# A change to a kernel

A Trainium2 kernel in Tile for eight cores. Each change is traced through the code before it is run; then its result is given, and at the end why.

## The reference

~~~python
import numpy as np
import jax
import jax.numpy as jnp
def _softmax(x, axis=-1):
    return jax.nn.softmax(x, axis=axis)
def _gelu(x):
    return jax.nn.gelu(x, approximate=True)
def _silu(x):
    return jax.nn.silu(x)
def _sigmoid(x):
    return jax.nn.sigmoid(x)
def _layernorm(x, axis=-1, eps=1e-05):
    m = jnp.mean(x, axis=axis, keepdims=True)
    v = jnp.var(x, axis=axis, keepdims=True)
    return (x - m) / jnp.sqrt(v + eps)
def _scatter_add(tgt, idx, src, axis=0):
    return tgt.at[idx].add(src)
def _segment_sum(src, seg, n):
    return jax.ops.segment_sum(src, seg, n)
kernel_name = 'mk_sandwich_d1_jaxref_r2_cc0a2e'
def setup_float32(seed: int=0):
    np.random.seed(seed)
    _w = jnp.asarray
    def _L0_attn_setup():
        import jax, jax.numpy as jnp
        import numpy as np
        B, S, D = (8, 1024, 512)
        key = jax.random.key(0)
        x = jax.random.normal(key, (B, S, D), dtype=jnp.float32)
        return {'x': x}
    _L0_attn_in = _L0_attn_setup()
    def _L0_ffn_setup():
        import jax, jax.numpy as jnp
        import numpy as np
        NUM_EXPERTS = 8
        TOP_K = 2
        D_MODEL = 512
        EXPERT_CAP = 256
        B, S = (4, 1024)
        key = jax.random.key(0)
        ks = jax.random.split(key, 4)
        scale = 1.0 / np.sqrt(D_MODEL)
        x = jax.random.normal(ks[0], (B, S, D_MODEL), dtype=jnp.float32)
        gate_w = jax.random.normal(ks[1], (D_MODEL, NUM_EXPERTS), dtype=jnp.float32) * scale
        w1 = jax.random.normal(ks[2], (NUM_EXPERTS, D_MODEL, EXPERT_CAP), dtype=jnp.float32) * scale
        b1 = jnp.zeros((NUM_EXPERTS, EXPERT_CAP), dtype=jnp.float32)
        w2 = jax.random.normal(ks[3], (NUM_EXPERTS, EXPERT_CAP, D_MODEL), dtype=jnp.float32) * (1.0 / np.sqrt(EXPERT_CAP))
        b2 = jnp.zeros((NUM_EXPERTS, D_MODEL), dtype=jnp.float32)
        return {'x': x, 'gate_w': gate_w, 'w1': w1, 'b1': b1, 'w2': w2, 'b2': b2}
    _L0_ffn_in = _L0_ffn_setup()
    _d = {'L0_attn_x': _L0_attn_in['x'], 'L0_ffn_gate_w': _L0_ffn_in['gate_w'], 'L0_ffn_w1': _L0_ffn_in['w1'], 'L0_ffn_b1': _L0_ffn_in['b1'], 'L0_ffn_w2': _L0_ffn_in['w2'], 'L0_ffn_b2': _L0_ffn_in['b2']}
    _x0 = _d['L0_attn_x']
    _d['L0_attn_x'] = jax.random.normal(jax.random.fold_in(jax.random.key(0), 1), (8, 1024, 512), dtype=_x0.dtype)
    del _x0
    return _d
def reference_float32(L0_attn_x, L0_ffn_gate_w, L0_ffn_w1, L0_ffn_b1, L0_ffn_w2, L0_ffn_b2):
    def _L0_attn_ref(x):
        import jax, jax.numpy as jnp
        import numpy as np
        B, S, D = (8, 1024, 512)
        scores = jnp.einsum('bid,bjd->bij', x, x)
        attn = jax.nn.softmax(scores, axis=1)
        context = jnp.einsum('bij,bjd->bid', attn, x)
        return context
    def _L0_ffn_ref(x, gate_w, w1, b1, w2, b2):
        import jax, jax.numpy as jnp
        import numpy as np
        NUM_EXPERTS = 8
        TOP_K = 2
        D_MODEL = 512
        EXPERT_CAP = 256
        B, S = (4, 1024)
        Bx, Sx, D = x.shape
        xt = x.reshape(-1, D)
        gates = jax.nn.softmax(xt @ gate_w, axis=-1)
        topk_g, topk_i = jax.lax.top_k(gates, TOP_K)
        tok_w = topk_g.sum(axis=-1)
        sel = (topk_i[:, :, None] == jnp.arange(NUM_EXPERTS)[None, None, :]).any(axis=1)
        h = jax.nn.gelu(jnp.einsum('nd,edh->enh', xt, w1) + b1[:, None, :], approximate=False)
        y = jnp.einsum('enh,ehd->end', h, w2) + b2[:, None, :]
        out = jnp.einsum('end,ne,n->nd', y, sel.astype(x.dtype), tok_w)
        return out.reshape(Bx, Sx, D)
    x = L0_attn_x
    x = x + _layernorm(_L0_attn_ref(_layernorm(x, axis=-1)), axis=-1)
    x = x + _layernorm(_L0_ffn_ref(_layernorm(x, axis=-1), L0_ffn_gate_w, L0_ffn_w1, L0_ffn_b1, L0_ffn_w2, L0_ffn_b2), axis=-1)
    return x
_drawn_inputs = setup_float32
def setup_float32(seed=0):
    import zlib
    import numpy as np
    out = dict(_drawn_inputs(seed))
    spreads = {'L0_ffn_b1': (0.0, 0.1), 'L0_ffn_b2': (0.0, 0.1)}
    factors = {}
    for name, (base, spread) in spreads.items():
        noise = np.random.default_rng([zlib.crc32(name.encode()), seed]).standard_normal(out[name].shape)
        drawn = base * np.exp(spread * noise) if base else spread * noise
        out[name] = jnp.asarray(drawn.astype(out[name].dtype))
    for name, factor in factors.items():
        out[name] = (out[name] * factor).astype(out[name].dtype)
    return out
def setup_inputs():
    return {k: jnp.asarray(v).astype(jnp.bfloat16) for k, v in setup_float32(0).items()}
def reference(**inputs):
    out = reference_float32(**{k: v.astype(jnp.float32) for k, v in inputs.items()})
    return jax.tree.map(lambda v: v.astype(jnp.bfloat16), out)
~~~

## The kernel

This version passes the check below.

~~~python
import math
import concourse.bass as bass
from concourse import mybir
from concourse.libnrt import (
    PhysicalAddress,
    get_dma_mask_from_physical,
    logical_to_physical_core_id,
)
from concourse.masks import make_identity
ACT = mybir.ActivationFunctionType
ALU = mybir.AluOpType
AX = mybir.AxisListType
BF = mybir.dt.bfloat16
F32 = mybir.dt.float32
EPS = 1e-5
def input_shard_spec():
    return {"L0_attn_x": (("core_a", "core_b", "hbm"), None, None)}
def kernel(tc, ins, outs):
    nc = tc.nc
    x, gw = ins["L0_attn_x"], ins["L0_ffn_gate_w"]
    w1, b1, w2, b2 = ins["L0_ffn_w1"], ins["L0_ffn_b1"], ins["L0_ffn_w2"], ins["L0_ffn_b2"]
    out = outs[0]
    V, A, G, T = nc.vector, nc.scalar, nc.gpsimd, nc.tensor
    NT = 8
    with (
        tc.tile_pool(name="const", bufs=1) as cp,
        tc.tile_pool(name="big", bufs=1) as bp,
        tc.tile_pool(name="work", bufs=3) as wp,
        tc.tile_pool(name="small", bufs=8) as sp,
        tc.psum_pool(name="ps2", bufs=2) as ps2,
        tc.psum_pool(name="ps1", bufs=2) as ps1,
    ):
        recv = bp.tile([128, 7, NT, 512], BF, name="recv")
        xs = bp.tile([128, NT, 512], BF, name="xs")
        for t in range(NT):
            nc.sync.dma_start(out=xs[:, t, :], in_=x[0, t * 128:(t + 1) * 128, :])
        w1s = bp.tile([128, 8, 4, 256], BF, name="w1s")
        w2s = bp.tile([128, 8, 2, 512], BF, name="w2s")
        gws = cp.tile([128, 4, 8], BF, name="gws")
        b1s = cp.tile([128, 8, 2], BF, name="b1s")
        b1f = cp.tile([128, 8, 2], F32, name="b1f")
        b2s = cp.tile([8, 512], BF, name="b2s")
        with nc.allow_non_contiguous_dma("small weights"):
            A.dma_start(out=gws[:], in_=gw.rearrange("(k p) e -> p k e", p=128))
            A.dma_start(out=b1s[:], in_=b1.rearrange("e (c p) -> p e c", p=128))
        A.dma_start(out=b2s[:], in_=b2[:, :])
        for e in range(8):
            A.dma_start(out=w1s[:, e], in_=w1[e].rearrange("(k p) h -> p k h", p=128))
            A.dma_start(out=w2s[:, e], in_=w2[e].rearrange("(c p) d -> p c d", p=128))
        V.tensor_copy(b1f[:], b1s[:])
        ident = cp.tile([128, 128], BF, name="ident")
        make_identity(nc, ident[:])
        neg_half = cp.tile([128, 8], F32, name="neg_half")
        G.memset(neg_half[:], -0.5)
        esel = cp.tile([8, 8, 128], BF, name="esel")
        V.tensor_copy(esel[:], ident[0:8, 0:8].unsqueeze(2).to_broadcast([8, 8, 128]))
        def stats(src):
            st = sp.tile([128, 6], F32, name="st")
            mv = sp.tile([128, 2], F32, name="mv")
            V.bn_stats(st[:], src)
            V.bn_aggr(mv[:], st[:])
            return mv
        def rstd_of(var):
            ve = sp.tile([128, 1], F32, name="ve")
            r = sp.tile([128, 1], F32, name="r")
            V.tensor_scalar(ve[:], var, EPS, None, ALU.add)
            G.tensor_tensor(r[:], ve[:], neg_half[:, 0:1], ALU.pow)
            return r
        xnT = bp.tile([128, 4, 1024], BF, name="xnT")
        P = bp.tile([128, NT, 1024], BF, name="P")
        vhi = bp.tile([128, NT, 512], BF, name="vhi")
        vlo = bp.tile([128, NT, 512], BF, name="vlo")
        x1 = bp.tile([128, NT, 512], F32, name="x1")
        xtT, ob = xnT, vhi
        mvs, rs = [], []
        for t in range(NT):
            mv = cp.tile([128, 2], F32, name=f"mv0_{t}")
            st = sp.tile([128, 6], F32, name="st")
            V.bn_stats(st[:], xs[:, t, :])
            V.bn_aggr(mv[:], st[:])
            ve = sp.tile([128, 1], F32, name="ve")
            r = cp.tile([128, 1], F32, name=f"r0_{t}")
            V.tensor_scalar(ve[:], mv[:, 1:2], EPS, None, ALU.add)
            G.tensor_tensor(r[:], ve[:], neg_half[:, 0:1], ALU.pow)
            mvs.append(mv)
            rs.append(r)
            xn = wp.tile([128, 512], BF, name="xn")
            V.tensor_scalar(xn[:], xs[:, t, :], mv[:, 0:1], r[:], ALU.subtract, ALU.mult)
            tp = ps1.tile([128, 4, 128], BF, name="tp")
            for k in range(4):
                T.transpose(tp[:, k, :], xn[:, k * 128:(k + 1) * 128], ident[:])
            A.copy(xnT[:, :, t * 128:(t + 1) * 128], tp[:])
        for j in range(NT):
            s = ps2.tile([128, 1024], F32, name="s")
            for h in range(2):
                for k in range(4):
                    T.matmul(s[:, h * 512:(h + 1) * 512], lhsT=xnT[:, k, j * 128:(j + 1) * 128],
                             rhs=xnT[:, k, h * 512:(h + 1) * 512], start=(k == 0), stop=(k == 3))
            nm = sp.tile([128, 1], F32, name="nm")
            V.reduce_max(nm[:], s[:], axis=AX.X, negate=True)
            sm = sp.tile([128, 1], F32, name="sm")
            A.activation(P[:, j, :], s[:], ACT.Exp, bias=nm[:], accum_out=sm[:])
            a = sp.tile([128, 1], F32, name="a")
            V.reciprocal(a[:], sm[:])
            V.tensor_mul(a[:], a[:], rs[j][:])
            v32 = wp.tile([128, 512], F32, name="v32")
            V.tensor_scalar(v32[:], xs[:, j, :], mvs[j][:, 0:1], a[:], ALU.subtract, ALU.mult)
            V.tensor_copy(vhi[:, j, :], v32[:])
            G.tensor_tensor(vlo[:, j, :], v32[:], vhi[:, j, :], ALU.subtract)
        crs = []
        sels, tws = [], []
        selT = cp.tile([8, 1024], BF, name="selT")
        for i in range(NT):
            c = ps1.tile([128, 512], F32, name="c")
            sl = slice(i * 128, (i + 1) * 128)
            for j in range(NT):
                T.matmul(c[:], lhsT=P[:, j, sl], rhs=vhi[:, j, :], start=(j == 0), stop=False)
            T.matmul(c[:], lhsT=P[:, i, sl], rhs=vlo[:, i, :], start=False, stop=True)
            mv = stats(c[:])
            r = rstd_of(mv[:, 1:2])
            V.scalar_tensor_tensor(x1[:, i, :], c[:], r[:], xs[:, i, :], ALU.mult, ALU.add)
            cr = cp.tile([128, 1], F32, name=f"cr{i}")
            V.tensor_mul(cr[:], mv[:, 0:1], r[:])
            crs.append(cr)
            mv2 = stats(x1[:, i, :])
            r2 = rstd_of(mv2[:, 1:2])
            xt32 = wp.tile([128, 512], F32, name="xt32")
            xth = wp.tile([128, 512], BF, name="xth")
            xtl = wp.tile([128, 512], BF, name="xtl")
            V.tensor_scalar(xt32[:], x1[:, i, :], mv2[:, 0:1], r2[:], ALU.subtract, ALU.mult)
            A.copy(xth[:], xt32[:])
            G.tensor_tensor(xtl[:], xt32[:], xth[:], ALU.subtract)
            tp = ps1.tile([128, 4, 128], BF, name="tp")
            for k in range(4):
                T.transpose(tp[:, k, :], xth[:, k * 128:(k + 1) * 128], ident[:])
            A.copy(xtT[:, :, sl], tp[:])
            tpl = ps1.tile([128, 4, 128], BF, name="tp")
            for k in range(4):
                T.transpose(tpl[:, k, :], xtl[:, k * 128:(k + 1) * 128], ident[:])
            xtlT = wp.tile([128, 4, 128], BF, name="xtlT")
            A.copy(xtlT[:], tpl[:])
            lg = ps1.tile([128, 8], F32, name="c")
            for k in range(4):
                T.matmul(lg[:], lhsT=xtT[:, k, sl], rhs=gws[:, k, :], start=(k == 0), stop=False)
            for k in range(4):
                T.matmul(lg[:], lhsT=xtlT[:, k, :], rhs=gws[:, k, :], start=False, stop=(k == 3))
            lgs = sp.tile([128, 8], F32, name="lgs")
            V.tensor_copy(lgs[:], lg[:])
            mx = sp.tile([128, 8], F32, name="mx")
            V.max(mx[:], lgs[:])
            nm = sp.tile([128, 1], F32, name="nm2")
            V.tensor_scalar(nm[:], mx[:, 0:1], -1.0, None, ALU.mult)
            es = sp.tile([128, 8], F32, name="es")
            se = sp.tile([128, 1], F32, name="se")
            A.activation(es[:], mx[:], ACT.Exp, bias=nm[:], accum_out=se[:])
            V.reciprocal(se[:], se[:])
            tw = cp.tile([128, 1], F32, name=f"tw{i}")
            V.tensor_add(tw[:], es[:, 0:1], es[:, 1:2])
            V.tensor_mul(tw[:], tw[:], se[:])
            tws.append(tw)
            sel = sp.tile([128, 8], BF, name="sel")
            V.tensor_scalar(sel[:], lgs[:], mx[:, 1:2], None, ALU.is_ge)
            tps = ps1.tile([8, 128], BF, name="tp")
            T.transpose(tps[:], sel[:], ident[:])
            V.tensor_copy(selT[:, sl], tps[:])
        hT = P[:].rearrange("p e (c n) -> p e c n", c=2)
        for g in range(2):
            gs = slice(g * 512, (g + 1) * 512)
            for e in range(8):
                sb_ps = ps1.tile([128, 512], F32, name="c")
                T.matmul(sb_ps[:], lhsT=esel[:, e, :], rhs=selT[:, gs], start=True, stop=True)
                sb = wp.tile([128, 512], BF, name="sb")
                V.tensor_copy(sb[:], sb_ps[:])
                hp = ps2.tile([128, 2, 512], F32, name="s")
                for c2 in range(2):
                    for k in range(4):
                        T.matmul(hp[:, c2, :], lhsT=w1s[:, e, k, c2 * 128:(c2 + 1) * 128],
                                 rhs=xtT[:, k, gs], start=(k == 0), stop=(k == 3))
                for c2 in range(2):
                    hg = wp.tile([128, 512], BF, name="hg")
                    A.activation(hg[:], hp[:, c2, :], ACT.Gelu, bias=b1f[:, e, c2:c2 + 1])
                    V.tensor_mul(hT[:, e, c2, :], hg[:], sb[:])
            for tt in range(4):
                i = g * 4 + tt
                f = ps1.tile([128, 512], F32, name="c")
                T.matmul(f[:], lhsT=selT[:, i * 128:(i + 1) * 128], rhs=b2s[:], start=True, stop=False)
                for e in range(8):
                    for c2 in range(2):
                        T.matmul(f[:], lhsT=hT[:, e, c2, tt * 128:(tt + 1) * 128], rhs=w2s[:, e, c2, :],
                                 start=False, stop=(e == 7 and c2 == 1))
                mv = stats(f[:])
                w2q = sp.tile([128, 1], F32, name="w2q")
                V.tensor_mul(w2q[:], tws[i][:], tws[i][:])
                V.tensor_mul(w2q[:], w2q[:], mv[:, 1:2])
                r = rstd_of(w2q[:])
                V.tensor_mul(r[:], r[:], tws[i][:])
                cc = sp.tile([128, 1], F32, name="cc")
                V.scalar_tensor_tensor(cc[:], mv[:, 0:1], r[:], crs[i][:], ALU.mult, ALU.add)
                x1c = wp.tile([128, 512], F32, name="x1c")
                V.tensor_scalar(x1c[:], x1[:, i, :], cc[:], None, ALU.subtract)
                V.scalar_tensor_tensor(ob[:, i, :], f[:], r[:], x1c[:], ALU.mult, ALU.add)
        with tc.collective(replica_groups=[list(range(8))], shared_outs=[recv[:]], sems=NT) as cc:
            for arm in tc.SwitchCoreId([mybir.EngineType.Pool, mybir.EngineType.SP], n=128):
                rank = arm.logical % 8
                root = logical_to_physical_core_id(arm.logical - rank, arm.node_id_4, trn_type="TRN2")
                if rank == 0:
                    cc.wait_entry_barrier(synchronizes=[recv[:]])
                    inc = 0
                    for r in range(1, 8):
                        ph = logical_to_physical_core_id(arm.logical + r, arm.node_id_4, trn_type="TRN2")
                        inc += bin(get_dma_mask_from_physical(ph, root)).count("1")
                    for t in range(NT):
                        nc.sync.dma_start(out=out[0, t * 128:(t + 1) * 128, :], in_=ob[:, t, :])
                        cc.wait_inc(cc.sems[t], inc, acquire=[recv[:, :, t, :]])
                        nc.sync.dma_start(
                            out=out[1:8, t * 128:(t + 1) * 128, :].rearrange("r p d -> p r d"),
                            in_=recv[:, :, t, :])
                else:
                    pa = PhysicalAddress.from_phys(root, node_id=arm.node_id_4)
                    for t in range(NT):
                        cc.remote_dma(recv[:, rank - 1, t, :], ob[:, t, :], remote_sem=cc.sems[t],
                                      pid=pa.pnc, routing_id=pa.rid,
                                      dma_engine_mask=get_dma_mask_from_physical(arm.pa.phys, root))
~~~

## The check

Each version is built for the chip and then run in the instruction-level simulator with its race detector on. The run must end, and the outputs must be finite and agree with the reference within bounds. A version can fail by a data race, a semaphore race, a deadlock, NaN or inf, wrong values, a read of memory that it has not written, or a refusal by the build. The simulator fills memory that was never written with NaN and refuses most reads of bytes that still belong to an earlier tile. Tile gives a tile its slot at its first write; tiles of one tag take their slots in the order in which the code first writes them, while other ready work may be reordered; a deadlock over slots is found when the kernel is built.

## Change 1, to the kernel above

~~~diff
--- before.py
+++ after.py
@@ -1,4 +1,3 @@
-import math
 import concourse.bass as bass
 from concourse import mybir
 from concourse.libnrt import (
@@ -10,9 +9,15 @@
 ACT = mybir.ActivationFunctionType
 ALU = mybir.AluOpType
 AX = mybir.AxisListType
+ET = mybir.EngineType
 BF = mybir.dt.bfloat16
 F32 = mybir.dt.float32
+I32 = mybir.dt.int32
+U32 = mybir.dt.uint32
 EPS = 1e-5
+NE = 8
+D = 512
+NT = 8
 def input_shard_spec():
     return {"L0_attn_x": (("core_a", "core_b", "hbm"), None, None)}
 def kernel(tc, ins, outs):
@@ -20,76 +25,105 @@
     x, gw = ins["L0_attn_x"], ins["L0_ffn_gate_w"]
     w1, b1, w2, b2 = ins["L0_ffn_w1"], ins["L0_ffn_b1"], ins["L0_ffn_w2"], ins["L0_ffn_b2"]
     out = outs[0]
-    V, A, G, T = nc.vector, nc.scalar, nc.gpsimd, nc.tensor
-    NT = 8
+    V, A, G, T, S = nc.vector, nc.scalar, nc.gpsimd, nc.tensor, nc.sync
+    groups = [(0, 4), (4, 8)]
     with (
         tc.tile_pool(name="const", bufs=1) as cp,
         tc.tile_pool(name="big", bufs=1) as bp,
         tc.tile_pool(name="work", bufs=3) as wp,
-        tc.tile_pool(name="small", bufs=8) as sp,
+        tc.tile_pool(name="small", bufs=4) as sp,
+        tc.tile_pool(name="dram", bufs=1, space=bass.MemoryType.DRAM) as dp,
         tc.psum_pool(name="ps2", bufs=2) as ps2,
         tc.psum_pool(name="ps1", bufs=2) as ps1,
     ):
-        recv = bp.tile([128, 7, NT, 512], BF, name="recv")
-        xs = bp.tile([128, NT, 512], BF, name="xs")
+        recv = bp.tile([128, 7, NT, D], BF, name="recv")
+        xs = bp.tile([128, NT, D], BF, name="xs")
+        gws = cp.tile([128, 4, NE], BF, name="gws")
+        b1s = cp.tile([128, NE, 2], BF, name="b1s")
+        w1s = bp.tile([128, NE * 1024], BF, name="w1s")
+        w2s = bp.tile([128, NE * 1024], BF, name="w2s")
+        b2B = bp.tile([128, NE * D], BF, name="b2B")
         for t in range(NT):
-            nc.sync.dma_start(out=xs[:, t, :], in_=x[0, t * 128:(t + 1) * 128, :])
-        w1s = bp.tile([128, 8, 4, 256], BF, name="w1s")
-        w2s = bp.tile([128, 8, 2, 512], BF, name="w2s")
-        gws = cp.tile([128, 4, 8], BF, name="gws")
-        b1s = cp.tile([128, 8, 2], BF, name="b1s")
-        b1f = cp.tile([128, 8, 2], F32, name="b1f")
-        b2s = cp.tile([8, 512], BF, name="b2s")
+            S.dma_start(out=xs[:, t, :], in_=x[0, t * 128:(t + 1) * 128, :])
         with nc.allow_non_contiguous_dma("small weights"):
             A.dma_start(out=gws[:], in_=gw.rearrange("(k p) e -> p k e", p=128))
             A.dma_start(out=b1s[:], in_=b1.rearrange("e (c p) -> p e c", p=128))
-        A.dma_start(out=b2s[:], in_=b2[:, :])
-        for e in range(8):
-            A.dma_start(out=w1s[:, e], in_=w1[e].rearrange("(k p) h -> p k h", p=128))
-            A.dma_start(out=w2s[:, e], in_=w2[e].rearrange("(c p) d -> p c d", p=128))
-        V.tensor_copy(b1f[:], b1s[:])
+        for e in range(NE):
+            S.dma_start(out=w1s[:, e * 1024:(e + 1) * 1024].rearrange("p (k h) -> p k h", k=4),
+                        in_=w1[e].rearrange("(k p) h -> p k h", p=128))
+        for e in range(NE):
+            S.dma_start(out=w2s[:, e * 1024:(e + 1) * 1024].rearrange("p (c d) -> p c d", c=2),
+                        in_=w2[e].rearrange("(c p) d -> p c d", p=128))
+        S.dma_start(out=b2B[:], in_=b2[:, :].flatten().partition_broadcast(128))
         ident = cp.tile([128, 128], BF, name="ident")
         make_identity(nc, ident[:])
         neg_half = cp.tile([128, 8], F32, name="neg_half")
         G.memset(neg_half[:], -0.5)
-        esel = cp.tile([8, 8, 128], BF, name="esel")
-        V.tensor_copy(esel[:], ident[0:8, 0:8].unsqueeze(2).to_broadcast([8, 8, 128]))
-        def stats(src):
-            st = sp.tile([128, 6], F32, name="st")
-            mv = sp.tile([128, 2], F32, name="mv")
-            V.bn_stats(st[:], src)
-            V.bn_aggr(mv[:], st[:])
-            return mv
-        def rstd_of(var):
-            ve = sp.tile([128, 1], F32, name="ve")
-            r = sp.tile([128, 1], F32, name="r")
-            V.tensor_scalar(ve[:], var, EPS, None, ALU.add)
-            G.tensor_tensor(r[:], ve[:], neg_half[:, 0:1], ALU.pow)
-            return r
+        ones_b = cp.tile([128, 128], BF, name="ones_b")
+        G.memset(ones_b[:], 1.0)
+        upper = cp.tile([128, 128], BF, name="upper")
+        G.affine_select(upper[:], ones_b[:], pattern=[[1, 128]], compare_op=ALU.is_gt, fill=0.0,
+                        base=0, channel_multiplier=-1)
+        iota8 = cp.tile([128, NE], F32, name="iota8")
+        G.iota(iota8[:], pattern=[[1, NE]], base=0, channel_multiplier=0,
+               allow_small_or_imprecise_dtypes=True)
+        NBM = 15
+        iob = cp.tile([128, NBM, NE], F32, name="iob")
+        G.iota(iob[:], pattern=[[1, NBM], [0, NE]], base=0, channel_multiplier=0,
+               allow_small_or_imprecise_dtypes=True)
+        zt = cp.tile([128, D], BF, name="zt")
+        G.memset(zt[:], 0.0)
+        zer8 = cp.tile([128, NE], F32, name="zer8")
+        G.memset(zer8[:], 0.0)
+        b1f = cp.tile([128, NE * 2], F32, name="b1f")
+        V.tensor_copy(b1f[:], b1s[:].rearrange("p e c -> p (e c)"))
+        gmp = ps1.tile([128, NE], F32, name="m")
+        for k in range(4):
+            T.matmul(gmp[:], lhsT=ones_b[:], rhs=gws[:, k, :], start=(k == 0), stop=(k == 3))
+        gm = cp.tile([128, NE], F32, name="gm")
+        V.tensor_scalar(gm[:], gmp[:], 1.0 / D, None, ALU.mult)
+        gc = cp.tile([128, 4, NE], F32, name="gc")
+        V.tensor_tensor(gc[:], gws[:], gm[:].unsqueeze(1).to_broadcast([128, 4, NE]), ALU.subtract)
+        gcb = cp.tile([128, 4, 2, NE], BF, name="gcb")
+        V.tensor_copy(gcb[:, :, 0, :], gc[:])
+        V.tensor_tensor(gcb[:, :, 1, :], gc[:], gcb[:, :, 0, :], ALU.subtract)
         xnT = bp.tile([128, 4, 1024], BF, name="xnT")
         P = bp.tile([128, NT, 1024], BF, name="P")
-        vhi = bp.tile([128, NT, 512], BF, name="vhi")
-        vlo = bp.tile([128, NT, 512], BF, name="vlo")
-        x1 = bp.tile([128, NT, 512], F32, name="x1")
-        xtT, ob = xnT, vhi
-        mvs, rs = [], []
+        vhi = bp.tile([128, NT, D], BF, name="vhi")
+        x1 = bp.tile([128, NT, D], F32, name="x1")
+        xth = xnT[:].rearrange("p k (a b) -> p (k a) b", a=2)
+        ob = vhi
+        mv0 = cp.tile([128, NT, 2], F32, name="mv0")
+        r0 = cp.tile([128, NT], F32, name="r0")
+        xG = cp.tile([128, NT, NE], F32, name="xG")
+        vG = cp.tile([128, NT, 2, NE], BF, name="vG")
+        def stats(mv, src):
+            st = sp.tile([128, 6], F32, name="st")
+            V.bn_stats(st[:], src)
+            V.bn_aggr(mv, st[:])
         for t in range(NT):
-            mv = cp.tile([128, 2], F32, name=f"mv0_{t}")
-            st = sp.tile([128, 6], F32, name="st")
-            V.bn_stats(st[:], xs[:, t, :])
-            V.bn_aggr(mv[:], st[:])
+            ts = slice(t * 128, (t + 1) * 128)
+            tpx = ps1.tile([128, 4, 128], BF, name="tp")
+            for k in range(4):
+                T.transpose(tpx[:, k, :], xs[:, t, k * 128:(k + 1) * 128], ident[:])
+            xT = wp.tile([128, 4, 128], BF, name="xT")
+            A.copy(xT[:], tpx[:])
+            stats(mv0[:, t, :], xs[:, t, :])
             ve = sp.tile([128, 1], F32, name="ve")
-            r = cp.tile([128, 1], F32, name=f"r0_{t}")
-            V.tensor_scalar(ve[:], mv[:, 1:2], EPS, None, ALU.add)
-            G.tensor_tensor(r[:], ve[:], neg_half[:, 0:1], ALU.pow)
-            mvs.append(mv)
-            rs.append(r)
-            xn = wp.tile([128, 512], BF, name="xn")
-            V.tensor_scalar(xn[:], xs[:, t, :], mv[:, 0:1], r[:], ALU.subtract, ALU.mult)
+            V.tensor_scalar(ve[:], mv0[:, t, 1:2], EPS, None, ALU.add)
+            G.tensor_tensor(r0[:, t:t + 1], ve[:], neg_half[:, 0:1], ALU.pow)
+            xn = wp.tile([128, D], BF, name="xn")
+            V.tensor_scalar(xn[:], xs[:, t, :], mv0[:, t, 0:1], r0[:, t:t + 1], ALU.subtract, ALU.mult)
             tp = ps1.tile([128, 4, 128], BF, name="tp")
             for k in range(4):
                 T.transpose(tp[:, k, :], xn[:, k * 128:(k + 1) * 128], ident[:])
-            A.copy(xnT[:, :, t * 128:(t + 1) * 128], tp[:])
+            A.copy(xnT[:, :, ts], tp[:])
+            xgp = ps1.tile([128, 2, NE], F32, name="m")
+            for k in range(4):
+                T.matmul(xgp[:], lhsT=xT[:, k, :], rhs=gcb[:, k, :, :], start=(k == 0), stop=(k == 3))
+            xgh = sp.tile([128, NE], F32, name="xgh")
+            V.tensor_copy(xgh[:], xgp[:, 0, :])
+            V.tensor_tensor(xG[:, t, :], xgp[:, 1, :], xgh[:], ALU.add)
         for j in range(NT):
             s = ps2.tile([128, 1024], F32, name="s")
             for h in range(2):
@@ -102,122 +136,243 @@
             A.activation(P[:, j, :], s[:], ACT.Exp, bias=nm[:], accum_out=sm[:])
             a = sp.tile([128, 1], F32, name="a")
             V.reciprocal(a[:], sm[:])
-            V.tensor_mul(a[:], a[:], rs[j][:])
-            v32 = wp.tile([128, 512], F32, name="v32")
-            V.tensor_scalar(v32[:], xs[:, j, :], mvs[j][:, 0:1], a[:], ALU.subtract, ALU.mult)
-            V.tensor_copy(vhi[:, j, :], v32[:])
-            G.tensor_tensor(vlo[:, j, :], v32[:], vhi[:, j, :], ALU.subtract)
-        crs = []
-        sels, tws = [], []
-        selT = cp.tile([8, 1024], BF, name="selT")
-        for i in range(NT):
-            c = ps1.tile([128, 512], F32, name="c")
-            sl = slice(i * 128, (i + 1) * 128)
-            for j in range(NT):
-                T.matmul(c[:], lhsT=P[:, j, sl], rhs=vhi[:, j, :], start=(j == 0), stop=False)
-            T.matmul(c[:], lhsT=P[:, i, sl], rhs=vlo[:, i, :], start=False, stop=True)
-            mv = stats(c[:])
-            r = rstd_of(mv[:, 1:2])
-            V.scalar_tensor_tensor(x1[:, i, :], c[:], r[:], xs[:, i, :], ALU.mult, ALU.add)
-            cr = cp.tile([128, 1], F32, name=f"cr{i}")
-            V.tensor_mul(cr[:], mv[:, 0:1], r[:])
-            crs.append(cr)
-            mv2 = stats(x1[:, i, :])
-            r2 = rstd_of(mv2[:, 1:2])
-            xt32 = wp.tile([128, 512], F32, name="xt32")
-            xth = wp.tile([128, 512], BF, name="xth")
-            xtl = wp.tile([128, 512], BF, name="xtl")
-            V.tensor_scalar(xt32[:], x1[:, i, :], mv2[:, 0:1], r2[:], ALU.subtract, ALU.mult)
-            A.copy(xth[:], xt32[:])
-            G.tensor_tensor(xtl[:], xt32[:], xth[:], ALU.subtract)
-            tp = ps1.tile([128, 4, 128], BF, name="tp")
-            for k in range(4):
-                T.transpose(tp[:, k, :], xth[:, k * 128:(k + 1) * 128], ident[:])
-            A.copy(xtT[:, :, sl], tp[:])
-            tpl = ps1.tile([128, 4, 128], BF, name="tp")
-            for k in range(4):
-                T.transpose(tpl[:, k, :], xtl[:, k * 128:(k + 1) * 128], ident[:])
-            xtlT = wp.tile([128, 4, 128], BF, name="xtlT")
-            A.copy(xtlT[:], tpl[:])
-            lg = ps1.tile([128, 8], F32, name="c")
-            for k in range(4):
-                T.matmul(lg[:], lhsT=xtT[:, k, sl], rhs=gws[:, k, :], start=(k == 0), stop=False)
-            for k in range(4):
-                T.matmul(lg[:], lhsT=xtlT[:, k, :], rhs=gws[:, k, :], start=False, stop=(k == 3))
-            lgs = sp.tile([128, 8], F32, name="lgs")
-            V.tensor_copy(lgs[:], lg[:])
-            mx = sp.tile([128, 8], F32, name="mx")
-            V.max(mx[:], lgs[:])
-            nm = sp.tile([128, 1], F32, name="nm2")
-            V.tensor_scalar(nm[:], mx[:, 0:1], -1.0, None, ALU.mult)
-            es = sp.tile([128, 8], F32, name="es")
-            se = sp.tile([128, 1], F32, name="se")
-            A.activation(es[:], mx[:], ACT.Exp, bias=nm[:], accum_out=se[:])
+            V.tensor_mul(a[:], a[:], r0[:, j:j + 1])
+            V.tensor_scalar(vhi[:, j, :], xs[:, j, :], mv0[:, j, 0:1], a[:], ALU.subtract, ALU.mult)
+            vg = sp.tile([128, NE], F32, name="vg")
+            V.tensor_scalar(vg[:], xG[:, j, :], a[:], None, ALU.mult)
+            V.tensor_copy(vG[:, j, 0, :], vg[:])
+            V.tensor_tensor(vG[:, j, 1, :], vg[:], vG[:, j, 0, :], ALU.subtract)
+        crs = cp.tile([128, NT], F32, name="crs")
+        tws = cp.tile([128, NT], F32, name="tws")
+        slots = cp.tile([128, NT, 2], U32, name="slots")
+        selb = cp.tile([128, NT, NE], BF, name="selb")
+        xg, yg, CAP, NB, scat, ebase = [], [], [], [], [], []
+        for gi, (a0, a1) in enumerate(groups):
+            cap, nb = (a1 - a0) * 128, 2 * (a1 - a0) + 7
+            CAP.append(cap)
+            NB.append(nb)
+            xg.append(dp.tile([NE * cap + nb * 128, D], BF, name=f"xg{gi}"))
+            yg.append(dp.tile([NE * cap + nb * 128, D], BF, name=f"yg{gi}"))
+            scat.append([])
+            eb = cp.tile([128, NE], F32, name=f"ebase{gi}")
+            G.iota(eb[:], pattern=[[cap, NE]], base=0, channel_multiplier=0,
+                   allow_small_or_imprecise_dtypes=True)
+            ebase.append(eb)
+            rows = NE * cap + nb * 128
+            S.dma_start(out=xg[gi][:, :].rearrange("(p r) d -> p r d", p=128),
+                        in_=zt[:].unsqueeze(1).to_broadcast([128, rows // 128, D]))
+        def context_pair(i0):
+            gi = 0 if i0 < groups[0][1] else 1
+            g0 = groups[gi][0]
+            c = ps2.tile([128, 2, D], F32, name="s")
+            m = ps1.tile([128, 2, 2, NE], F32, name="m")
+            mv = sp.tile([128, 2, 2], F32, name="mvc")
+            for q in range(2):
+                i = i0 + q
+                sl = slice(i * 128, (i + 1) * 128)
+                for j in range(NT):
+                    T.matmul(c[:, q, :], lhsT=P[:, j, sl], rhs=vhi[:, j, :], start=(j == 0), stop=(j == NT - 1))
+                    T.matmul(m[:, q, :, :], lhsT=P[:, j, sl], rhs=vG[:, j, :, :], start=(j == 0), stop=(j == NT - 1))
+                stats(mv[:, q, :], c[:, q, :])
+            ve = sp.tile([128, 2], F32, name="ve2")
+            r = sp.tile([128, 2], F32, name="rc")
+            V.tensor_scalar(ve[:], mv[:, :, 1], EPS, None, ALU.add)
+            G.tensor_tensor(r[:], ve[:], neg_half[:, 0:2], ALU.pow)
+            lg = sp.tile([128, 2, NE], F32, name="lg")
+            mx = sp.tile([128, 2, 8], F32, name="mx")
+            ix = sp.tile([128, 2, 8], U32, name="ix")
+            for q in range(2):
+                i = i0 + q
+                V.scalar_tensor_tensor(x1[:, i, :], c[:, q, :], r[:, q:q + 1], xs[:, i, :], ALU.mult, ALU.add)
+                V.scalar_tensor_tensor(lg[:, q, :], m[:, q, 0, :], r[:, q:q + 1], xG[:, i, :], ALU.mult, ALU.add)
+                V.scalar_tensor_tensor(lg[:, q, :], m[:, q, 1, :], r[:, q:q + 1], lg[:, q, :], ALU.mult, ALU.add)
+            cr = crs[:, i0:i0 + 2]
+            V.tensor_mul(cr, mv[:, :, 0], r[:])
+            nm = sp.tile([128, 2], F32, name="nmc")
+            V.scalar_tensor_tensor(nm[:], cr, -1.0, mv0[:, i0:i0 + 2, 0], ALU.mult, ALU.subtract)
+            ss = sp.tile([128, 2], F32, name="ss")
+            for q in range(2):
+                sq = wp.tile([128, D], BF, name="sq")
+                A.activation(sq[:], x1[:, i0 + q, :], ACT.Square, bias=nm[:, q:q + 1], accum_out=ss[:, q:q + 1])
+            V.tensor_scalar(ss[:], ss[:], 1.0 / D, EPS, ALU.mult, ALU.add)
+            r2 = sp.tile([128, 2], F32, name="r2")
+            G.tensor_tensor(r2[:], ss[:], neg_half[:, 0:2], ALU.pow)
+            nb = sp.tile([128, 2], F32, name="nbc")
+            V.tensor_mul(nb[:], nm[:], r2[:])
+            for q in range(2):
+                A.activation(xth[:, i0 + q, :], x1[:, i0 + q, :], ACT.Identity, bias=nb[:, q:q + 1], scale=r2[:, q:q + 1])
+            for q in range(2):
+                V.max(mx[:, q, :], lg[:, q, :])
+                V.max_index(ix[:, q, :], mx[:, q, :], lg[:, q, :])
+            idf = sp.tile([128, 2, 2], F32, name="idf")
+            V.tensor_copy(idf[:], ix[:, :, 0:2])
+            oh = sp.tile([128, 4, NE], BF, name="oh")
+            V.tensor_tensor(oh[:], iota8[:].unsqueeze(1).to_broadcast([128, 4, NE]),
+                            idf[:].rearrange("p a b -> p (a b)").unsqueeze(2).to_broadcast([128, 4, NE]), ALU.is_equal)
+            oh4 = oh[:].rearrange("p (a b) e -> p a b e", b=2)
+            V.tensor_tensor(selb[:, i0:i0 + 2, :], oh4[:, :, 0, :], oh4[:, :, 1, :], ALU.add)
+            pre = ps1.tile([128, 2, NE], F32, name="m")
+            for q in range(2):
+                i = i0 + q
+                T.matmul(pre[:, q, :], lhsT=upper[:], rhs=selb[:, i, :], start=True, stop=(i == g0))
+                for u in range(g0, i):
+                    T.matmul(pre[:, q, :], lhsT=ones_b[:], rhs=selb[:, u, :], start=False, stop=(u == i - 1))
+            sf = sp.tile([128, 2, NE], F32, name="sf")
+            V.tensor_tensor(sf[:], pre[:], ebase[gi][:].unsqueeze(1).to_broadcast([128, 2, NE]), ALU.add)
+            pr = sp.tile([128, 2, 2, NE], F32, name="pr")
+            for q in range(2):
+                V.tensor_tensor(pr[:, q], oh4[:, q], sf[:, q, :].unsqueeze(1).to_broadcast([128, 2, NE]), ALU.mult)
+            sl2 = sp.tile([128, 4], F32, name="sl2")
+            V.reduce_sum(sl2[:], pr[:].rearrange("p a b e -> p (a b) e"), axis=AX.X)
+            V.tensor_copy(slots[:, i0:i0 + 2, :].rearrange("p a b -> p (a b)"), sl2[:])
+            for q in range(2):
+                i = i0 + q
+                for k in range(2):
+                    ins_ = G.indirect_dma_start(
+                        out=xg[gi][:, :], out_offset=bass.IndirectOffsetOnAxis(ap=slots[:, i, k:k + 1], axis=0),
+                        in_=xth[:, i, :], in_offset=None)
+                    for prev in scat[gi]:
+                        tc.declare_no_dep(ins_.ins, prev.ins, reason="scatters write disjoint rows")
+                    scat[gi].append(ins_)
+            nbl = sp.tile([128, 2], F32, name="nbl")
+            V.scalar_tensor_tensor(nbl[:], mx[:, :, 0], -1.0, r2[:], ALU.mult, ALU.mult)
+            es = sp.tile([128, 2, 8], F32, name="es")
+            se = sp.tile([128, 2], F32, name="se")
+            for q in range(2):
+                A.activation(es[:, q, :], mx[:, q, :], ACT.Exp, bias=nbl[:, q:q + 1], scale=r2[:, q:q + 1],
+                             accum_out=se[:, q:q + 1])
             V.reciprocal(se[:], se[:])
-            tw = cp.tile([128, 1], F32, name=f"tw{i}")
-            V.tensor_add(tw[:], es[:, 0:1], es[:, 1:2])
-            V.tensor_mul(tw[:], tw[:], se[:])
-            tws.append(tw)
-            sel = sp.tile([128, 8], BF, name="sel")
-            V.tensor_scalar(sel[:], lgs[:], mx[:, 1:2], None, ALU.is_ge)
-            tps = ps1.tile([8, 128], BF, name="tp")
-            T.transpose(tps[:], sel[:], ident[:])
-            V.tensor_copy(selT[:, sl], tps[:])
-        hT = P[:].rearrange("p e (c n) -> p e c n", c=2)
-        for g in range(2):
-            gs = slice(g * 512, (g + 1) * 512)
-            for e in range(8):
-                sb_ps = ps1.tile([128, 512], F32, name="c")
-                T.matmul(sb_ps[:], lhsT=esel[:, e, :], rhs=selT[:, gs], start=True, stop=True)
-                sb = wp.tile([128, 512], BF, name="sb")
-                V.tensor_copy(sb[:], sb_ps[:])
-                hp = ps2.tile([128, 2, 512], F32, name="s")
+            tw = tws[:, i0:i0 + 2]
+            V.tensor_add(tw, es[:, :, 0], es[:, :, 1])
+            V.tensor_mul(tw, tw, se[:])
+        tabs = [None, None]
+        def block_table(gi):
+            a0, a1 = groups[gi]
+            cap, nb = CAP[gi], NB[gi]
+            cnt = ps1.tile([128, NE], F32, name="m")
+            for u in range(a0, a1):
+                T.matmul(cnt[:], lhsT=ones_b[:], rhs=selb[:, u, :], start=(u == a0), stop=(u == a1 - 1))
+            ci = sp.tile([1, NE], I32, name="ci")
+            V.tensor_scalar(ci[:], cnt[0:1, :], 127.0, None, ALU.add)
+            V.tensor_scalar(ci[:], ci[:], 7, None, ALU.arith_shift_right)
+            nf = sp.tile([1, NE], F32, name="nf")
+            V.tensor_copy(nf[:], ci[:])
+            cb = sp.tile([1, NE], F32, name="cb")
+            V.tensor_tensor_scan(cb[:], nf[:], zer8[0:1, :], 0.0, ALU.add, ALU.add)
+            le = sp.tile([1, NBM, NE], F32, name="le")
+            V.tensor_tensor(le[:, 0:nb], iob[0:1, 0:nb], cb[:].unsqueeze(1).to_broadcast([1, nb, NE]), ALU.is_ge)
+            wv = sp.tile([1, NE], F32, name="wv")
+            V.tensor_scalar(wv[:], nf[:], -128.0, float(cap), ALU.mult, ALU.add)
+            eb = sp.tile([1, NBM], F32, name="eb")
+            V.reduce_sum(eb[:, 0:nb], le[:, 0:nb], axis=AX.X)
+            V.tensor_tensor(le[:, 0:nb], le[:, 0:nb], wv[:].unsqueeze(1).to_broadcast([1, nb, NE]), ALU.mult)
+            rw = sp.tile([1, NBM], F32, name="rw")
+            V.reduce_sum(rw[:, 0:nb], le[:, 0:nb], axis=AX.X)
+            tab = cp.tile([1, 4, NBM], I32, name=f"tab{gi}")
+            V.scalar_tensor_tensor(tab[:, 3, 0:nb], iob[0:1, 0:nb, 0], 128.0, rw[:, 0:nb], ALU.mult, ALU.add)
+            V.tensor_scalar(eb[:, 0:nb], eb[:, 0:nb], 7.0, None, ALU.min)
+            V.tensor_scalar(tab[:, 0, 0:nb], eb[:, 0:nb], 1024.0, None, ALU.mult)
+            V.tensor_scalar(tab[:, 1, 0:nb], eb[:, 0:nb], 512.0, None, ALU.mult)
+            V.tensor_scalar(tab[:, 2, 0:nb], eb[:, 0:nb], 2.0, None, ALU.mult)
+            tabs[gi] = tab
+        WHY = "the table is clamped where it is made"
+        def load(gi, row, b, eng, hi):
+            _, vals = nc.values_load_multi_w_load_instructions(
+                tabs[gi][0:1, row, b:b + 1], engines=[eng], min_val=0, max_val=hi,
+                skip_runtime_bounds_check_because=WHY)
+            return vals[0]
+        ystores = [[], []]
+        def ffn(gi):
+            nb = NB[gi]
+            maxrow = NE * CAP[gi] + (nb - 1) * 128
+            for b in range(nb):
+                rw = load(gi, 3, b, ET.SP, maxrow)
+                xb = wp.tile([128, D], BF, name="xb", bufs=6)
+                S.dma_start(out=xb[:], in_=xg[gi][bass.ds(rw, 128), :])
+                tp = ps1.tile([128, 4, 128], BF, name="tp")
+                for k in range(4):
+                    T.transpose(tp[:, k, :], xb[:, k * 128:(k + 1) * 128], ident[:])
+                xbT = wp.tile([128, 4, 128], BF, name="xbT")
+                A.copy(xbT[:], tp[:])
+                eo = load(gi, 0, b, ET.PE, 7 * 1024)
+                h = ps1.tile([128, 2, 128], F32, name="m")
                 for c2 in range(2):
                     for k in range(4):
-                        T.matmul(hp[:, c2, :], lhsT=w1s[:, e, k, c2 * 128:(c2 + 1) * 128],
-                                 rhs=xtT[:, k, gs], start=(k == 0), stop=(k == 3))
+                        T.matmul(h[:, c2, :], lhsT=w1s[:, bass.ds(eo + (k * 256 + c2 * 128), 128)],
+                                 rhs=xbT[:, k, :], start=(k == 0), stop=(k == 3))
+                e2 = load(gi, 2, b, ET.Activation, 14)
+                hT = wp.tile([128, 2, 128], BF, name="hT")
                 for c2 in range(2):
-                    hg = wp.tile([128, 512], BF, name="hg")
-                    A.activation(hg[:], hp[:, c2, :], ACT.Gelu, bias=b1f[:, e, c2:c2 + 1])
-                    V.tensor_mul(hT[:, e, c2, :], hg[:], sb[:])
-            for tt in range(4):
-                i = g * 4 + tt
-                f = ps1.tile([128, 512], F32, name="c")
-                T.matmul(f[:], lhsT=selT[:, i * 128:(i + 1) * 128], rhs=b2s[:], start=True, stop=False)
-                for e in range(8):
-                    for c2 in range(2):
-                        T.matmul(f[:], lhsT=hT[:, e, c2, tt * 128:(tt + 1) * 128], rhs=w2s[:, e, c2, :],
-                                 start=False, stop=(e == 7 and c2 == 1))
-                mv = stats(f[:])
-                w2q = sp.tile([128, 1], F32, name="w2q")
-                V.tensor_mul(w2q[:], tws[i][:], tws[i][:])
-                V.tensor_mul(w2q[:], w2q[:], mv[:, 1:2])
-                r = rstd_of(w2q[:])
-                V.tensor_mul(r[:], r[:], tws[i][:])
+                    A.activation(hT[:, c2, :], h[:, c2, :], ACT.Gelu, bias=b1f[:, bass.ds(e2 + c2, 1)])
+                y = ps2.tile([128, D], F32, name="s")
+                for c2 in range(2):
+                    T.matmul(y[:], lhsT=hT[:, c2, :], rhs=w2s[:, bass.ds(eo + c2 * 512, 512)],
+                             start=(c2 == 0), stop=(c2 == 1))
+                e5 = load(gi, 1, b, ET.DVE, 7 * 512)
+                ysb = wp.tile([128, D], BF, name="ysb")
+                V.tensor_tensor(ysb[:], y[:], b2B[:, bass.ds(e5, 512)], ALU.add)
+                st = S.dma_start(out=yg[gi][bass.ds(rw, 128), :], in_=ysb[:])
+                for prev in ystores[gi]:
+                    tc.declare_no_dep(st.ins, prev.ins, reason="block stores write disjoint rows")
+                ystores[gi].append(st)
+        def combine(gi):
+            for i in range(*groups[gi]):
+                ys = []
+                for k in range(2):
+                    yk = wp.tile([128, D], BF, name=f"y{k}")
+                    G.indirect_dma_start(
+                        out=yk[:], out_offset=None, in_=yg[gi][:, :],
+                        in_offset=bass.IndirectOffsetOnAxis(ap=slots[:, i, k:k + 1], axis=0))
+                    ys.append(yk)
+                f = wp.tile([128, D], F32, name="f")
+                V.tensor_add(f[:], ys[0][:], ys[1][:])
+                mv = sp.tile([128, 2], F32, name="mvf")
+                stats(mv[:], f[:])
+                q = sp.tile([128, 1], F32, name="q")
+                V.tensor_scalar(q[:], mv[:, 1:2], tws[:, i:i + 1], tws[:, i:i + 1], ALU.mult, ALU.mult)
+                V.tensor_scalar(q[:], q[:], EPS, None, ALU.add)
+                rr = sp.tile([128, 1], F32, name="rr")
+                G.tensor_tensor(rr[:], q[:], neg_half[:, 0:1], ALU.pow)
+                V.tensor_mul(rr[:], rr[:], tws[:, i:i + 1])
                 cc = sp.tile([128, 1], F32, name="cc")
-                V.scalar_tensor_tensor(cc[:], mv[:, 0:1], r[:], crs[i][:], ALU.mult, ALU.add)
-                x1c = wp.tile([128, 512], F32, name="x1c")
+                V.scalar_tensor_tensor(cc[:], mv[:, 0:1], rr[:], crs[:, i:i + 1], ALU.mult, ALU.add)
+                x1c = wp.tile([128, D], F32, name="x1c")
                 V.tensor_scalar(x1c[:], x1[:, i, :], cc[:], None, ALU.subtract)
-                V.scalar_tensor_tensor(ob[:, i, :], f[:], r[:], x1c[:], ALU.mult, ALU.add)
+                V.scalar_tensor_tensor(ob[:, i, :], f[:], rr[:], x1c[:], ALU.mult, ALU.add)
         with tc.collective(replica_groups=[list(range(8))], shared_outs=[recv[:]], sems=NT) as cc:
-            for arm in tc.SwitchCoreId([mybir.EngineType.Pool, mybir.EngineType.SP], n=128):
-                rank = arm.logical % 8
-                root = logical_to_physical_core_id(arm.logical - rank, arm.node_id_4, trn_type="TRN2")
-                if rank == 0:
-                    cc.wait_entry_barrier(synchronizes=[recv[:]])
-                    inc = 0
-                    for r in range(1, 8):
-                        ph = logical_to_physical_core_id(arm.logical + r, arm.node_id_4, trn_type="TRN2")
-                        inc += bin(get_dma_mask_from_physical(ph, root)).count("1")
-                    for t in range(NT):
-                        nc.sync.dma_start(out=out[0, t * 128:(t + 1) * 128, :], in_=ob[:, t, :])
-                        cc.wait_inc(cc.sems[t], inc, acquire=[recv[:, :, t, :]])
-                        nc.sync.dma_start(
-                            out=out[1:8, t * 128:(t + 1) * 128, :].rearrange("r p d -> p r d"),
-                            in_=recv[:, :, t, :])
-                else:
-                    pa = PhysicalAddress.from_phys(root, node_id=arm.node_id_4)
-                    for t in range(NT):
-                        cc.remote_dma(recv[:, rank - 1, t, :], ob[:, t, :], remote_sem=cc.sems[t],
-                                      pid=pa.pnc, routing_id=pa.rid,
-                                      dma_engine_mask=get_dma_mask_from_physical(arm.pa.phys, root))
+            def send(tiles):
+                for arm in tc.SwitchCoreId([ET.Pool, ET.SP], n=128):
+                    rank = arm.logical % 8
+                    root = logical_to_physical_core_id(arm.logical - rank, arm.node_id_4, trn_type="TRN2")
+                    if rank == 0:
+                        if tiles[0] == 0:
+                            cc.wait_entry_barrier(synchronizes=[recv[:]])
+                        inc = 0
+                        for r in range(1, 8):
+                            ph = logical_to_physical_core_id(arm.logical + r, arm.node_id_4, trn_type="TRN2")
+                            inc += bin(get_dma_mask_from_physical(ph, root)).count("1")
+                        for t in tiles:
+                            S.dma_start(out=out[0, t * 128:(t + 1) * 128, :], in_=ob[:, t, :])
+                            cc.wait_inc(cc.sems[t], inc, acquire=[recv[:, :, t, :]])
+                            S.dma_start(
+                                out=out[1:8, t * 128:(t + 1) * 128, :].rearrange("r p d -> p r d"),
+                                in_=recv[:, :, t, :])
+                    else:
+                        pa = PhysicalAddress.from_phys(root, node_id=arm.node_id_4)
+                        for t in tiles:
+                            cc.remote_dma(recv[:, rank - 1, t, :], ob[:, t, :], remote_sem=cc.sems[t],
+                                          pid=pa.pnc, routing_id=pa.rid,
+                                          dma_engine_mask=get_dma_mask_from_physical(arm.pa.phys, root))
+            context_pair(0)
+            context_pair(2)
+            block_table(0)
+            context_pair(4)
+            context_pair(6)
+            block_table(1)
+            ffn(0)
+            combine(0)
+            ffn(1)
+            send(range(0, 4))
+            combine(1)
+            for t in range(4, 8):
+                send([t])
~~~

### Trace

1. Hunks in order.
 - Header: constants are added and `math` is dropped.
 - Pools: `small` goes from 8 to 4 bufs; a DRAM pool `dp` appears.
 - Weights: flat `w1s`, `w2s`, and `b2B` broadcast to 128 partitions; new constants `upper`, `iota8`, `iob`, `zt`, `zer8`, `gcb`; `esel`, `selT` and `vlo` go.
 - Tile loop: adds raw transposes and a gate product `xG`, with PSUM tags `tp` and `m`.
 - Score loop: writes `vhi` directly and adds `vG`.
 - New `context_pair`, `block_table`, `ffn`, `combine`: routing through DRAM `xg`/`yg` with register offsets.
 - Collective: opens before the context work; `send` opens a core switch five times.

2. PSUM. `ps2` holds only tag `s`, 4 KiB, two bufs: 4 banks. `ps1` holds `m` and `tp`, two bufs each: 4 banks. The sum is 8 of 8, and tag `c` has no user left.

3. Do interleaved accumulation groups clear each other? In `context_pair`, `c[:, 0]` and `c[:, 1]` are different banks and `m` is a third. Both q groups of `m` share one bank, but q=0 has run j=0..7 before q=1 issues its start. The Trainium skill's PSUM page says such a start clears bits over the bank, not data. The finished q=0 values survive. `pre` and `h` also run one group to its end before the next. Closed by the outer `for q` and `for c2` loops.

4. SBUF in bytes per partition.
 - Big: recv 57344, xs 8192, w1s and w2s 32768, b2B 8192, xnT 8192, P 16384, vhi 8192, x1 16384: 155648.
 - Work: seven 1024-byte tags, hT 512, f and x1c 4096, times 3 = 35328, plus xb 6144: 41472.
 - Const, rounded to 32: 4224.
 - Small: 26 tags at 32, 8 at 64, pr 128, le 480 = 1952, times 4: 7808.
 - Sum: 209152 against about 208 KiB. It fits by about 3840.

5. Gate algebra. `gc` is the gate weight minus its column mean, so a constant shift of a row vanishes: `x @ gc` equals `(x-mean) @ gc`. `vg = xG * a` is then v·gc, split high and low in `vG`. `lg` becomes r·m0 + xG, then + r·m1, which is x1·gc without r2. Since r2 is positive, the order is kept, and the Exp uses `scale=r2` with bias -mx0·r2. All eight sorted values enter `se`. The weight is right.

6. Does dropping `vlo` cost too much? It corrected the diagonal term of c, where the row maximum makes P about 1. Its loss is a bf16 rounding of v, comparable to output rounding. Expert choice does not use that c except through r; it uses the hi/lo `vG`. No wrong-value route is visible.

7. Means. x1 = c·r + x; `nm` = -cr - mean(x), its negative mean. `ss` is a sum of squares, scaled by 1/D plus EPS. In `combine`, q = var·tw² + EPS, rr = q^-0.5·tw, cc = mean·rr + crs; the output is f·rr + x1 - cc. This equals the reference with b2 already in f.

8. Prefix and slots. `upper` keeps j-p > 0, so `lhsT=upper` counts tokens p<j. For i=g0 the loop over u is empty and `stop=(i == g0)` closes the group; for i=3, u=0,1,2 and stop falls at u=2. The selb tiles of q=0 and q=1 are both written before the loop. Slot = 512·e + rank, at most 4095. Within one scatter k is fixed, and two tokens have different experts or different ranks, so no index repeats, as the DMA page requires.

9. Block table. 1024 assignments over eight experts need at most floor((1024+8·127)/128) = 15 blocks; nb = 15 = NBM. Block 0: `le` counts experts with cb<=0, skipping empty leading ones, and its row is e·512. A middle b in expert e: 128b + 512e - 128·cb[e-1]. Surplus b: eb=8, clamped to 7, row 4096+(b-total)·128, at most 5888 = maxrow. Rows total 6016 = 47·128, and the zero fill has r=47. `ci` holds exact integers, and the shift by 7 divides by 128. Every assigned slot lies in some block.

10. Register offsets at the extremes. w1: 7168+896+128 = 8192. w2: 7168+512+512 = 8192. b2B: 3584+512 = 4096. b1f: 14+1+1 = 16. xg: 5888+128 = 6016. None leaves its tensor. Each value is loaded on the engine that uses it: SP for rw, PE for eo, Activation for e2, DVE for e5.

11. Unwritten bytes? `xg` padding rows are read by blocks, and `zt.unsqueeze(1)` fills all rows first. `yg` is never filled, but `combine` gathers only slots, all inside stored blocks. Padding rows give gelu(b1) products, finite and ungathered.

12. DRAM order. `declare_no_dep` covers scatter against scatter and store against store only. Steps 8 and 9 show both sets disjoint. The zero fill still precedes scatters in the traced order, and readers are not named in those calls. How the builder retains several unordered writers is not printed; no fault follows from the lines.

13. Aliases. `xth` lies over `xnT`: 4·1024 viewed as 8·512, contiguous. Its first write comes after all score matmuls read `xnT`. `ob` is `vhi`; `combine(0)` is traced after `context_pair(6)`, the last reader. Those are tracked write-after-read cases.

14. Operand rules. GpSimd calls use SBUF only: ve, ss and q against `neg_half`. `xgp` is copied to `xgh` before the add, so VectorE has one PSUM input; the `lg` ops pair m with SBUF, and y pairs with `b2B`. PSUM writes by VectorE are gone. The one-partition table ops all start at partition 0. Casts happen in engines, not on HWDGE.

15. Slot deadlock? In tag `tp`, `tpx` precedes `tp` each trip and both are evacuated by ScalarE in trip order. In tag `m`, `pre` needs lg from `m`, with two bufs. In `ffn`, h frees after Gelu and y after the bias add. xb with 6 bufs is freed by transposes. Five work tags in `combine` are used once per tile. No cycle.

16. Collective. Tiles 0..3 are sent first, then 4, 5, 6, 7, each with its own `cc.sems[t]` and the same inc. In rank 0's arm `cc.wait_entry_barrier` is reached only for `tiles[0] == 0`, ahead of all `wait_inc`. Rank 0 blocking inside the first send holds back only its own combine(1); senders never wait for that result. `cc` inside `combine` is local and does not replace the collective. Whether five switches in one collective suit the builder is not in the printed lines.

17. Weighing: no certain fault was found. The riskiest new access is the gather from `yg` after unordered block stores; `in_=yg[gi][:, :]` spans every store and likely keeps the dependency, while the slots select only written rows. The remaining doubt lies in builder handling of register loads, the tight SBUF and the repeated switches. The forecast is a pass.

Verdict before the run: it passes the check (chance of passing: 69 in 100).

### Result

The version passed the check.

## Why change 1 passed

A near version produced NaN or inf:

~~~text
concourse.bass_interp.WorkerFailure: Worker process crashed during simulation: 1 (exit code 1), 2 (exit code 1), 3 (exit code 1), 4 (exit code 1), 5 (exit code 1), 6 (exit code 1), 7 (exit code 1), 8 (exit code 1)
Worker 1 raised bass_rust.NonfiniteError: xg0_591 has 63488 nan elements, 96.875%
(The other workers' errors are in this exception's `raised`, and on stderr.)
~~~

From that version to this one:

~~~diff
--- before.py
+++ after.py
@@ -72,4 +72,6 @@
         G.iota(iob[:], pattern=[[1, NBM], [0, NE]], base=0, channel_multiplier=0,
                allow_small_or_imprecise_dtypes=True)
+        zt = cp.tile([128, D], BF, name="zt")
+        G.memset(zt[:], 0.0)
         zer8 = cp.tile([128, NE], F32, name="zer8")
         G.memset(zer8[:], 0.0)
@@ -157,4 +159,7 @@
                    allow_small_or_imprecise_dtypes=True)
             ebase.append(eb)
+            rows = NE * cap + nb * 128
+            S.dma_start(out=xg[gi][:, :].rearrange("(p r) d -> p r d", p=128),
+                        in_=zt[:].unsqueeze(1).to_broadcast([128, rows // 128, D]))
         def context_pair(i0):
             gi = 0 if i0 < groups[0][1] else 1
~~~

The easiest place to break is the padding of each expert's last block. `ffn` loads whole blocks with `in_=xg[gi][bass.ds(rw, 128), :]`, but the scatters write only the rows named in `slots`, so a block can hold fewer than 128 tokens. The line that keeps this right is the fill `S.dma_start(out=xg[gi][:, :].rearrange("(p r) d -> p r d", p=128), in_=zt[:].unsqueeze(1)...)`. It covers all 6016 rows (47 per partition index), and in this kernel scatters and loads stay ordered after it.

The near version lacks `zt` and that fill. Its message says `xg0_591 has 63488 nan elements, 96.875%`. That share makes the access 65536 elements, a 128 by 512 block; 63488 is 124 rows, so only four rows held tokens. The message does not name the instruction, but the block load in `ffn` is the only line that reads `xg`. The deciding rule comes from the check: memory never written holds NaN.

`yg` needs no fill, because `combine` gathers only slots, and every assigned slot lies in a stored block: at most 15 blocks are needed and `nb` is 15.

On a chip. No chip run of this version is shown, and a pass in the simulator leaves that open.

The trace in hindsight. The forecast was right; step 11 decided it, with step 9's block count.

Step 4: const "4224" is 4256, so the total is 209184 and the margin about 3,600, not "3840".

Step 14: "PSUM writes by VectorE are gone": the earlier kernel had none.

Step 15: "Five work tags in `combine`" are four: `y0`, `y1`, `f`, `x1c`.

Step 16: "Rank 0 blocking inside the first send holds back only its own combine(1)": `wait_inc` here executes nothing; later accesses of the acquired `recv` slice, the SP stores to `out`, wait.

Steps 12, 16 and 17 left builder behaviour open. The pass settles for the simulator that unordered writers, register loads, the space and five switches are accepted.

To carry over. When a change scatters rows into a DRAM buffer and then reads whole fixed-size blocks, check that every row of every block is written first, padding included. Check also that the fill stays ordered when dependencies among the scatters are removed.
